# A change to a kernel

A Trainium2 kernel in raw Bass. Each change is traced through the code before it is run; then its result is given, and at the end why.

## The inputs

The reference program's inputs, by name, type and shape:

~~~text
L0_attn_x: float32 [8, 512, 256]
L0_attn_Wqkv_w: float32 [768, 256]
L0_attn_Wqkv_b: float32 [768]
L0_attn_gn_w: float32 [256]
L0_attn_gn_b: float32 [256]
L0_attn_out_w: float32 [256, 256]
L0_attn_out_b: float32 [256]
L0_ffn_gate_w: float32 [8, 256]
L0_ffn_w1: float32 [8, 1024, 256]
L0_ffn_w2: float32 [8, 256, 1024]
L0_ffn_w3: float32 [8, 1024, 256]
L0_c: float32 [8, 256]
L0_wmod: float32 [256, 1536]
~~~

## The kernel

This version passes the check below. Parts that the changes do not touch are left out, as marked.

~~~python
from contextlib import ExitStack
import numpy as np
import concourse.bass as bass
from concourse import mybir
from concourse.alu_op_type import AluOpType as ALU
F32 = mybir.dt.float32
F32R = mybir.dt.float32r
BF16 = mybir.dt.bfloat16
I32 = mybir.dt.int32
U32 = mybir.dt.uint32
ACT = mybir.ActivationFunctionType
AX_X = mybir.AxisListType.X
P = 128
B, S, D = 8, 512, 256
E, F = 8, 1024
HEAD = 8
KH = D // P
NJ = S // P
BLK = 256
NT = BLK // P
NF = F // P
NTF = 512 // P
GAT = 1
SPLIT = 6
RAT = 3
LAG = 3
CAP = B * S + BLK
META = D
TOK, BAT = D + E, D + E + 1
RW = D + E + 2
NOROW = 1 << 20
NCH = F // P
WC = 3 * KH * F // NCH
EPS = 1e-5
JITTER = 2.0 * 0.01
def constants():
    p = np.arange(P)
    parts = {
        "ident": np.eye(P),
        "mask": np.tile(p[:, None] // HEAD == p[None, :] // HEAD, (1, KH)),
# ... lines 41 to 43 left out
        "iota": np.tile(np.arange(E), (P, NJ)),
        "region": np.tile(np.arange(E) * CAP, (P, 1)),
        "token": np.stack([p[:, None] * NJ + np.arange(NJ)[None, :], np.zeros((P, NJ))], 2).reshape(P, 2 * NJ),
        "step": np.tile([S, 1], (P, NJ)),
# ... lines 48 to 54 left out
MODC = {"cT": KH * B, "wmodc": KH * 2 * D}
MODB = {"ob": D, "wmodb": KH * 4 * D}
ATTP = {"wqkv": KH * 3 * D, "bkv": 2 * D, "ow": KH * D, "gate": KH * E, "bq": KH, "gnw": KH, "gnb": KH}
def wait(eng, sem, value):
    if not (isinstance(value, int) and value <= 0):
        eng.wait_ge(sem, value)
def steps(eng, step, first, last, lo, hi):
    for i in range(first, lo):
        step(i, i % 2)
    with eng.Fori(0, (hi - lo + 1) // 2) as m:
        for s in range(2):
            step(m * 2 + (lo + s), (lo + s) % 2)
    for i in range(hi + 1, last + 1):
        step(i, i % 2)
def has(b):
    return not isinstance(b, int) or 0 <= b < B
def blocks_of(v):
    full = ((v >> 1) & 31).with_bounds(min_val=1, max_val=B * S // BLK)
    return full, v & 1, v >> 6
def experts(eng, tab, expert):
    def pair(e, last):
        v = [eng.value_load(tab[0:1, bass.ds(e + half, 1)], min_val=2, max_val=64 * 64 - 1) for half in range(2)]
        for half in range(2):
            expert(e + half, half, not (last and half), *blocks_of(v[half]))
    with eng.Fori(0, E // 2 - 1) as m:
        pair(m * 2, False)
    pair(E - 2, True)
def adaln_moe_kernel(nc, x, modc_in, modb_in, attp, cst, we, out):
    _, CW = constants()
    ctx = ExitStack()
    with ctx:
        def sb(name, shape, dt=F32, stack=ctx):
            return stack.enter_context(nc.sbuf_tensor(name, shape, dt))
        def sem(name):
            return ctx.enter_context(nc.semaphore(name))
        modscr = nc.dram_tensor("modscr", [B, 3 * D], F32, kind="Internal").ap()
        gaoscr = nc.dram_tensor("gaoscr", [2, B, D], F32, kind="Internal").ap()
        gbscr = nc.dram_tensor("gbscr", [B, D], F32, kind="Internal").ap()
        xg = nc.dram_tensor("xg", [E * CAP, RW], F32, kind="Internal").ap()
        C = sb("C", [P, sum(n for _, n in CW.values())])
        whi = [sb("whi0", [P, NCH * WC], F32R), None]
        wlo = [sb("wlo0", [P, NCH * WC], F32R), None]
        raw = sb("raw", [P, NCH * WC])
        base = sb("base", [P, E])
        spare = sb("spare", [P, E])
        tabf = sb("tabf", [P, 4, E])
        tabi = sb("tabi", [P, E], I32)
        tab = sb("tab", [P, 3 * E + 1], I32)
        padt = sb("padt", [P, 1, RW])
        def c(name):
            a, n = CW[name]
            return C[:, a:a + n]
        att = ExitStack()
        X = sb("X", [P, B * NJ * D], stack=att)
        with ExitStack() as first:
            M1 = sb("M1", [P, sum(MODC.values())], stack=first)
            M2 = sb("M2", [P, sum(MODB.values())], stack=first)
        bd = sb("bd", [P, KH, P], stack=att)
        gT = sb("gT", [P, KH, S], stack=att)
        stc = sb("stc", [P, KH, 6], stack=att)
        mvc = sb("mvc", [P, KH, 2], stack=att)
        qT = sb("qT", [P, KH, S], stack=att)
        owg = sb("owg", [P, KH, D], stack=att)
        lgT = sb("lgT", [E, S], stack=att)
        A1 = sb("A1", [P, sum(ATTP.values())], stack=att)
# ... lines 120 to 125 left out
        gaol = sb("gaol", [B, D], F32R, stack=att)
        gao = sb("gao", [2, B, D], F32R, stack=att)
        both = sb("both", [2, P], F32R, stack=att)
        modb = [sb(f"modb{q}", [P, 3, D], stack=att) for q in range(2)]
        xn = sb("xn", [P, NJ, D], stack=att)
# ... lines 131 to 147 left out
        gns = sb("gns", [P, 2, KH], stack=att)
# ... lines 149 to 172 left out
        att.close()
        whi[1] = sb("whi1", [P, NCH * WC], F32R)
        wlo[1] = sb("wlo1", [P, NCH * WC], F32R)
        rows = sb("rows", [P, NT, D])
        meta = sb("meta", [P, NT, RW - D])
# ... lines 178 to 182 left out
        hhi = sb("hhi", [P, NF, BLK], F32R)
        hlo = sb("hlo", [P, NF, BLK], F32R)
        gbr = sb("gbr", [P, NT, D])
        ysb = sb("ysb", [P, NT, D])
        ps = [ctx.enter_context(nc.psum_tensor(f"ps{i}", [P, 512], F32)) for i in range(8)]
        c_ld, mc_ld, mr_ld, a_ld = sem("c_ld"), sem("mc_ld"), sem("mr_ld"), sem("a_ld")
        x_ld = [sem(f"x_ld{n}") for n in range(4)]
        raw_ld = sem("raw_ld")
        mc_exp, mc_sil, mc_ps, mc_v, mc_st, mb_ld = (sem(n) for n in ("mc_exp", "mc_sil", "mc_ps", "mc_v", "mc_st", "mb_ld"))
        ini, held = sem("ini"), sem("held")
        ln1_l, bn1, xn_r = (sem(n) for n in ("ln1_l", "bn1", "xn_r"))
        root_l, root = sem("root_l"), sem("root")
        wq_h, wq_l, hTf_r, hTl_r = (sem(n) for n in ("wq_h", "wq_l", "hTf_r", "hTl_r"))
        t1_ps, hT_r, q_ps, qT_r, kv_ps, kv_r, ktv_ps, bd_r = (
            sem(n) for n in ("t1_ps", "hT_r", "q_ps", "qT_r", "kv_ps", "kv_r", "ktv_ps", "bd_r"))
        c_ps, cs_l, cs_r, g_ps, g_cp, gn_l, gn_r, gT_r, owg_r = (
            sem(n) for n in ("c_ps", "cs_l", "cs_r", "g_ps", "g_cp", "gn_l", "gn_r", "gT_r", "owg_r"))
        gv_l, gv_r = sem("gv_l"), sem("gv_r")
        gao_ld, o_ps, x1_r, x1_st = (sem(n) for n in ("gao_ld", "o_ps", "x1_r", "x1_st"))
        ln2_l, bn2, xn2_r, md_l, h2_r = (sem(n) for n in ("ln2_l", "bn2", "xn2_r", "md_l", "h2_r"))
        t2_ps, h2T_r, lT_ps, lT_r, l_ps, ro_l, dc_r, ex_r, mk_r, r_ps, rp_l, sl_r, scat = (
            sem(n) for n in ("t2_ps", "h2T_r", "lT_ps", "lT_r", "l_ps", "ro_l", "dc_r", "ex_r", "mk_r", "r_ps", "rp_l", "sl_r", "scat"))
        short_r = sem("short_r")
        scat_end = [sem(f"scat_end{n}") for n in range(2)]
        wp_h, wp_l = sem("wp_h"), sem("wp_l")
        tb_l, tab_r, pad_r, pad_st = (sem(n) for n in ("tb_l", "tab_r", "pad_r", "pad_st"))
        row_ld, tp_ps, xh_r, xT_r, gu_ps, sg_r, hf_r, hi_r, hs_r = (
            sem(n) for n in ("row_ld", "tp_ps", "xh_r", "xT_r", "gu_ps", "sg_r", "hf_r", "hi_r", "hs_r"))
        y_ps, y_r, gb_ld, add_st, mt_ld, id_r = (sem(n) for n in ("y_ps", "y_r", "gb_ld", "add_st", "mt_ld", "id_r"))
        def part(tile, table, name):
            at = 0
            for n, w in table.items():
                if n == name:
                    return tile[:, at:at + w]
                at += w
            raise KeyError(name)
# ... lines 219 to 229 left out
        def routed_rows(b, q):
            return h2_last if isinstance(b, int) and b == B - 1 else h2[q]
        def xb(b, off=0, n=NJ * D):
            return X[:, bass.ds(b * (NJ * D) + off, n)]
        def split(ap, **kw):
            return ap.rearrange("p (a b) -> p a b", **kw)
        def flat(tile):
            return tile[:, :, :, :].rearrange("p a b c -> p (a b c)")
        def hold(eng, s, value):
            if not (isinstance(value, int) and value <= 0):
                eng.wait_ge(s, value)
                eng.sem_inc(held, 1)
        def linker(eng, s, b, per, wait_ge=lambda eng, s, v: eng.wait_ge(s, v)):
            n = [0]
            def link(ins):
                n[0] += 1
                assert n[0] <= per
                ins.then_inc(s, 1)
                wait_ge(eng, s, b * per + n[0])
            return link
        def load_chunk(eng, e, n):
            eng.dma_start(raw[:, n * WC:(n + 1) * WC],
                          we[bass.ds(e, 1), :, n * WC:(n + 1) * WC].rearrange("o p n -> (o p) n")).then_inc(raw_ld, 16)
        def slots(b, q):
            return slot_last if isinstance(b, int) and b == B - 1 else slot[q]
        def pad(eng, e):
            first = eng.value_load(tab[0:1, bass.ds(e + 2 * E, 1)], min_val=0, max_val=E * CAP - BLK)
            eng.dma_start(xg[bass.ds(first, BLK), :].rearrange("(p t) d -> p t d", t=NT),
                          padt[:, :, :].broadcast_to([P, NT, RW])).then_inc(pad_st, 16)
        block = ctx.enter_context(nc.Block())
        @block.sync
        def _(sp):
# ... lines 262 to 277 left out
            def load_mod(b, q):
                sp.dma_start(modb[q][:, :, :].rearrange("p a n -> p (a n)"),
                             modscr[bass.ds(b, 1), :].broadcast_to([P, 3 * D])).then_inc(mb_ld, 16)
            load_mod(0, 0)
            sp.dma_start(gao[:, :, :].bitcast(F32), gaoscr).then_inc(gao_ld, 16)
            sp.wait_ge(mb_ld, 16)
            load_mod(1, 1)
            for n in range(NCH):
                load_chunk(sp, 0, n)
            def store(b, q):
                hold(sp, x1_r, b * 2 + 2)
                sp.dma_start(ov[bass.ds(b, 1), :, :].rearrange("o p n -> (o p) n"), xb(b)).then_inc(x1_st, 16)
            def step(b, q):
                hold(sp, mb_ld, b * 16 + 32)
                hold(sp, h2_r, b + 1)
                load_mod(b + 2, q)
                store(b, q)
# ... lines 295 to 297 left out
            def refill(lo, hi):
                for n in range(lo, hi):
                    sp.wait_ge(wp_l, n + 1)
                    load_chunk(sp, 1, n)
            def load_rows(first, g):
                hold(sp, tp_ps, g + 1)
                sp.dma_start(rows[:, :, :], xg[bass.ds(first, BLK), 0:D].rearrange("(t p) d -> p t d", t=NT))\
                  .then_inc(row_ld, 16)
# ... lines 306 to 320 left out
            def expert(e, half, more, full, tail, g0):
# ... lines 322 to 325 left out
                if more:
                    pad(sp, e + 1)
                with sp.If(n > 1):
                    with sp.Fori(1, n) as k:
                        load_rows(e * CAP + k * BLK, g0 + k)
                if more:
# ... lines 332 to 339 left out
        def _(pe):
            pe.wait_ge(mc_ld, 16)
            pe.wait_ge(mc_sil, 3)
            for n, ch in enumerate((1, 0)):
                for h in range(KH):
                    for k in range(KH):
                        mm = pe.matmul(ps[6][:, (n * KH + h) * B:(n * KH + h + 1) * B],
                                       wmodc[:, k, ch * D + h * P:ch * D + (h + 1) * P], sT[:, k, :],
                                       start=(k == 0), stop=(k == KH - 1))
            mm.then_inc(mc_ps, 1)
            pe.wait_ge(c_ld, 16)
            pe.wait_ge(a_ld, 16)
            def step(i, q):
                cur, nxt, prv, old = has(i), has(i + 1), has(i - 1), has(i - 2)
                if nxt:
                    pe.wait_ge(xn_r, i + 2)
                    for h in range(KH):
                        for j in range(NJ):
                            mm = pe.transpose(ps[h][:, j * P:(j + 1) * P], xn[:, j, h * P:(h + 1) * P], ident)
                        mm.then_inc(t1_ps, 1)
                if cur:
                    pe.wait_ge(bd_r, i + 1)
                if old:
                    for k in range(KH):
                        hold(pe, h2T_r, (i - 2) * 2 + k + 1)
                        mm = pe.matmul(ps[6][0:E, :], gate[:, k, :], h2T[:, k, :], start=(k == 0), stop=(k == KH - 1))
                    mm.then_inc(lT_ps, 1)
                if cur:
                    pe.wait_ge(qT_r, i * 2 + 2)
                    wait(pe, x1_r, i * 2)
                    for h in range(KH):
                        pe.matmul(ps[2 + h][:, :], bd[:, h, :], qT[:, h, :], start=True, stop=True).then_inc(c_ps, 1)
                if old:
                    hold(pe, lT_r, i - 1)
                    for j in range(NJ):
                        mm = pe.transpose(ps[6][:, 256 + j * E:256 + (j + 1) * E], lgT[:, j * P:(j + 1) * P],
                                          C[0:E, CW["ident"][0]:CW["ident"][0] + E])
                    mm.then_inc(l_ps, 1)
                if isinstance(i, int) and i == -1:
                    pe.wait_ge(mr_ld, 16)
                    for n, ch in enumerate((2, 4, 3, 5)):
                        for k in range(KH):
                            mm = pe.matmul(ps[2 + n // 2][0:B, n % 2 * D:(n % 2 + 1) * D], sT[:, k, :],
                                           wmodb[:, k, (ch - 2) * D:(ch - 1) * D], start=(k == 0), stop=(k == KH - 1))
                    mm.then_inc(mc_ps, 1)
                    pe.wait_ge(ini, 1)
                    pe.wait_ge(wq_l, 1)
                if nxt:
                    for n, (w, h_) in enumerate(((wqh, hTh), (wql, hTh), (wqh, hTl))):
                        for m in range(KH):
                            for k in range(KH):
                                if m == 0 and h_ is hTl:
                                    pe.wait_ge(hTl_r, (i + 1) * 2 + k + 1)
                                elif m == 0 and n == 0:
                                    pe.wait_ge(hT_r, (i + 1) * 2 + k + 1)
                                mm = pe.matmul(ps[4 + m][:, :], w[:, k, m * P:(m + 1) * P], h_[:, k, :],
                                               start=(n == 0 and k == 0), stop=(n == 2 and k == KH - 1))
                            if n == 2:
                                mm.then_inc(q_ps, 1)
                def ranks():
                    pe.wait_ge(mk_r, i - 1)
                    for j in range(NJ + 1):
                        o = ps[7][:, 64 + j * E:64 + (j + 1) * E]
                        for n in range(min(j + 1, NJ)):
                            mm = pe.matmul(o, trib[:, P:2 * P] if n < j else trib[:, 0:P], mk[:, n * E:(n + 1) * E],
                                           start=(n == 0), stop=(n == min(j, NJ - 1)))
                    mm.then_inc(r_ps, 1)
                def averages():
                    pe.wait_ge(cs_r, i + 1)
                    pe.matmul(ps[6][:, 0:2 * KH], c("avg"), chst[:, :, :].rearrange("p a b -> p (a b)"),
                              start=True, stop=True).then_inc(g_ps, 1)
                if cur and not nxt:
                    averages()
                if old and not nxt:
                    ranks()
                if nxt:
                    for j in range(NJ):
                        if old and j == RAT:
                            ranks()
                        if cur and j == GAT:
                            averages()
                        if j == 0:
                            pe.wait_ge(hTf_r, (i + 1) * 2 + 2)
                        if j >= 2:
                            pe.wait_ge(qT_r, (i + 1) * 2 + j - 1)
                        for n, (h_, w) in enumerate(((hTh, wqh), (hTh, wql), (hTl, wqh))):
                            for k in range(KH):
                                mm = pe.matmul(ps[(0, 1, 4, 5)[j]][:, :], h_[:, k, j * P:(j + 1) * P],
                                               w[:, k, D:3 * D], start=(n == 0 and k == 0), stop=(n == 2 and k == KH - 1))
                        mm.then_inc(kv_ps, 1)
                    wait(pe, g_cp, i + 1)
                    for h in range(KH):
                        for j in range(NJ):
                            if h == 0:
                                pe.wait_ge(kv_r, (i + 1) * NJ + j + 1)
                            mm = pe.matmul(ps[6][:, h * P:(h + 1) * P], kv[:, j, h * P:(h + 1) * P],
                                           kv[:, j, D + h * P:D + (h + 1) * P], start=(j == 0), stop=(j == NJ - 1))
                    mm.then_inc(ktv_ps, 1)
                def project(n):
                    for j in (2 * n, 2 * n + 1):
                        o = ps[2 + n][:, j % 2 * D:(j % 2 + 1) * D]
                        pe.matmul(o, both[:, :], gao[:, bass.ds(i, 1), :], start=True, stop=False)
                        for k in range(KH):
                            mm = pe.matmul(o, gT[:, k, j * P:(j + 1) * P], owg[:, k, :], start=False, stop=(k == KH - 1))
                    mm.then_inc(o_ps, 1)
                if cur:
                    pe.wait_ge(gT_r, i * 2 + 2)
                    pe.wait_ge(owg_r, i + 1)
                    if isinstance(i, int) and i == 0:
                        pe.wait_ge(gao_ld, 16)
                    project(0)
                    project(1)
                if prv:
                    pe.wait_ge(h2_r, i)
                    for h in range(KH):
                        for j in range(NJ):
                            mm = pe.transpose(ps[4 + h][:, j * P:(j + 1) * P], routed_rows(i - 1, 1 - q)[:, j, h * P:(h + 1) * P], ident)
                        mm.then_inc(t2_ps, 1)
            steps(pe, step, -1, B + 1, 2, B - 3)
            def turn(g):
                pe.wait_ge(row_ld, g * 16 + 16)
                for k in range(KH):
                    for t in range(NT):
                        mm = pe.transpose(ps[7][:, k * BLK + t * P:k * BLK + (t + 1) * P], rows[:, t, k * P:(k + 1) * P],
                                          ident)
                mm.then_inc(tp_ps, 1)
            def expert(e, half, more, full, tail, g0):
                hi, lo = whi[half], wlo[half]
                hold(pe, wp_l, (e + 1) * NCH)
                def up(g, f):
                    pe.wait_ge(hf_r, g * NF + f + 1)
                    for n_, o in enumerate((0, BLK)):
                        for a, b_ in ((hi, xhi), (lo, xhi), (hi, xlo)):
                            if f == 0 and n_ == 0 and b_ is xlo:
                                pe.wait_ge(xT_r, g + 1)
                            for k in range(KH):
                                at = (n_ * KH + k) * F + f * P
                                mm = pe.matmul(ps[f % 4][:, o:o + BLK], a[:, at:at + P], b_[:, k, :],
                                               start=(k == 0 and a is hi and b_ is xhi),
                                               stop=(k == KH - 1 and b_ is xlo))
                    mm.then_inc(gu_ps, 1)
                def down(g, f):
                    pe.wait_ge(hs_r, g * NF + f + 1)
                    if f == 0:
                        pe.wait_ge(y_r, g + 1)
                    at = (2 * KH * F) + f * D
                    for t in range(NT):
                        for a, b_ in ((hhi, hi), (hlo, hi), (hhi, lo)):
                            mm = pe.matmul(ps[4 + t][:, 0:D], a[:, f, t * P:(t + 1) * P], b_[:, at:at + D],
                                           start=(f == 0 and a is hhi and b_ is hi),
                                           stop=(f == NF - 1 and b_ is lo))
                    if f == NF - 1:
                        mm.then_inc(y_ps, 1)
                def hidden(g, c_, n):
                    pe.wait_ge(hf_r, g * NF + c_ * NTF + NTF + 4)
                    for j in range(NTF):
                        mm = pe.transpose(ps[2 * c_][:, j * P:(j + 1) * P],
                                          hf[:, 2 * c_ + j // NT, j % NT * P:(j % NT + 1) * P], ident)
                    mm.then_inc(gu_ps, n)
# ... lines 499 to 545 left out
        def _(act):
            act.wait_ge(mc_ld, 16)
            act.activation(sT1[:, :, :], cT, ACT.Exp, scale=-1.0).then_inc(mc_exp, 1)
            def norm(b, dst, w, nth):
                act.wait_ge(root, nth)
                for j in range(NJ):
                    ins = act.activation(dst(j), xb(b, j * D, D), ACT.Identity, bias=nm[:, 1, w, j:j + 1],
                                         scale=rs[:, w, j:j + 1])
                return ins
            def second_norm(b, q):
                rows_ = routed_rows(b, 1 - q)
                norm(b, lambda j: rows_[:, j, 0:D], 0, b + 4).then_inc(xn2_r, 1)
            def first_norm(b):
                wait(act, t1_ps, b * 2)
                norm(b, lambda j: xn[:, j, :], 1, b + 1).then_inc(xn_r, 1)
            def high_weights(dst, chunk):
                act.activation(whi[dst][:, bass.ds(chunk * WC, WC)], raw[:, bass.ds(chunk * WC, WC)], ACT.Copy)\
                    .then_inc(wp_h, 1)
            def high_chunks(chunks):
                act.wait_ge(raw_ld, 16 * NCH)
                for n in chunks:
                    high_weights(0, n)
            def exponents(b):
                act.wait_ge(dc_r, b + 1)
                act.activation(flat(ex), flat(dc), ACT.Exp, scale=-1.0).then_inc(ex_r, 1)
            first_norm(0)
            act.wait_ge(a_ld, 16)
            act.activation(wqh[:, :, :], wqkv, ACT.Copy).then_inc(wq_h, 1)
            act.wait_ge(mc_v, 2)
            def step(i, q):
                cur, nxt, prv, old, nx2 = has(i), has(i + 1), has(i - 1), has(i - 2), has(i + 2)
                last = not nxt
                def keep_logits():
                    act.wait_ge(lT_ps, i - 1)
                    act.activation(lgT[:, :], ps[6][0:E, :], ACT.Copy).then_inc(lT_r, 1)
                if old and not nxt:
                    keep_logits()
                if nxt:
                    hold(act, hTl_r, (i + 1) * 2)
                    for dst, ready in ((hTh, hT_r), (hT, hTf_r)):
                        if old and dst is hT:
                            keep_logits()
                        for h in range(KH):
                            if dst is hTh:
                                hold(act, t1_ps, (i + 1) * 2 + h + 1)
                            act.activation(dst[:, h, :], ps[h][:, :], ACT.Identity, bias=modc[:, 1, h, bass.ds(i + 1, 1)],
                                           scale=modc[:, 0, h, bass.ds(i + 1, 1)]).then_inc(ready, 1)
                if not cur and nx2:
                    first_norm(i + 2)
                if nxt:
                    for m in range(KH):
                        act.wait_ge(q_ps, (i + 1) * 2 + m + 1)
                        act.activation(qT[:, m, :], ps[4 + m][:, :], ACT.Identity, bias=bq[:, m:m + 1]).then_inc(qT_r, 1)
                if old and nxt:
                    exponents(i - 2)
                if prv:
                    if nxt:
                        wait(act, scat, 16 + (i - 2) * 128)
                        second_norm(i - 1, q)
                if cur and nx2:
                    first_norm(i + 2)
                if last and i == B:
                    second_norm(B - 1, q)
                if old and not nxt:
                    exponents(i - 2)
                if last and i == B - 1:
                    high_chunks((0,))
                if last and i == B:
                    high_chunks((3, 4))
                if last and i == B + 1:
                    act.activation(spare[:, 7:8], c("ones")[:, 0:1], ACT.Silu)
                if cur:
                    act.wait_ge(gn_r, i + 1)
                    for h in range(KH):
                        act.activation(gT[:, h, :], ps[2 + h][:, :], ACT.Identity, bias=gns[:, 1, h:h + 1],
                                       scale=gns[:, 0, h:h + 1]).then_inc(gT_r, 1)
                if last and i == B - 1:
                    wait(act, scat, 16 + (i - 2) * 128)
                    second_norm(i - 1, q)
                    high_chunks((1, 2))
                if prv:
                    for h in range(KH):
                        act.wait_ge(t2_ps, (i - 1) * 2 + h + 1)
                        act.activation(h2T[:, h, :], ps[4 + h][:, :], ACT.Copy).then_inc(h2T_r, 1)
                if last and i == B:
                    high_chunks((5, 6, 7))
            steps(act, step, -1, B + 1, 2, B - 3)
            act.wait_ge(sl_r, B)
            def turned(g):
                act.wait_ge(tp_ps, g + 2)
                act.activation(xhi[:, :, :].rearrange("p k n -> p (k n)"), ps[7][:, :], ACT.Copy).then_inc(xh_r, 1)
            turned(0)
            act.wait_ge(tab_r, 1)
            act.wait_ge(x1_st, 16 * B)
            def expert(e, half, more, full, tail, g0):
                def high(g, f):
                    act.wait_ge(hf_r, g * NF + f + 1 + 4)
                    act.activation(hhi[:, f, :], hf[:, f, :], ACT.Copy).then_inc(hi_r, 1)
                def refill(n):
                    if not isinstance(e, int):
                        hold(act, wp_l, (e + 1) * NCH + n + 1)
                        load_chunk(act, e + 2, n)
# ... lines 648 to 666 left out
                    def gate(c_, n, m):
                        act.wait_ge(gu_ps, g * NF + n)
                        act.activation(hf[:, NTF + 2 * c_:NTF + 2 * c_ + 2, :].rearrange("p a b -> p (a b)"), ps[2 * c_][:, :],
                                       ACT.Silu).then_inc(sg_r, m)
                    def high_half(c_, n):
                        act.wait_ge(gu_ps, g * NF + n)
                        act.activation(hhi[:, c_ * NTF:(c_ + 1) * NTF, 0:P], split(ps[2 * c_][:, :], a=NTF), ACT.Copy)\
                            .then_inc(hi_r, NTF)
# ... lines 675 to 687 left out
        def _(dve):
            dve.wait_ge(mc_exp, 1)
            dve.tensor_scalar(sT2[:, :, :], sT1[:, :, :], 1.0, None, ALU.add).then_inc(mc_sil, 1)
            dve.wait_ge(mc_sil, 1)
            dve.reciprocal(sT1[:, :, :], sT2[:, :, :]).then_inc(mc_sil, 1)
            dve.wait_ge(mc_sil, 2)
            dve.tensor_tensor(sT[:, :, :], sT1[:, :, :], cT, ALU.mult).then_inc(mc_sil, 1)
            def layer_stats(b, w, l, taken, out_sem):
                for j in range(NJ):
                    ins = dve.bn_stats(st[:, w, j, :], xb(b, j * D, D))
                ins.then_inc(l, 1)
                hold(dve, root, taken)
                hold(dve, l, b * 2 + 1)
                for j in range(NJ):
                    ins = dve.bn_aggr(mv[:, w, j, :], st[:, w, j, :])
                ins.then_inc(l, 1)
                hold(dve, l, b * 2 + 2)
                dve.tensor_scalar(nm[:, 0, w, :], mv[:, w, :, 0], -1.0, None, ALU.mult).then_inc(out_sem, 1)
            def first_stats(b):
                if isinstance(b, int):
                    dve.wait_ge(x_ld[min(b, 3)], 16)
                layer_stats(b, 1, ln1_l, b, bn1)
            first_stats(0)
            dve.wait_ge(mc_ps, 1)
            dve.tensor_scalar(modc[:, 0, :, :], split(ps[6][:, 0:KH * B], a=KH), 1.0, None, ALU.add).then_inc(mc_v, 1)
            dve.tensor_copy(modc[:, 1, :, :], split(ps[6][:, KH * B:2 * KH * B], a=KH)).then_inc(mc_v, 1)
            dve.wait_ge(c_ld, 16)
# ... lines 715 to 717 left out
            dve.tensor_copy(trib[:, :], C[:, CW["before"][0]:CW["before"][0] + 2 * P]).then_inc(ini, 1)
# ... lines 719 to 723 left out
            dve.wait_ge(wq_h, 1)
            dve.tensor_tensor(wql[:, :, :], wqkv, wqh[:, :, :].bitcast(F32), ALU.subtract).then_inc(wq_l, 1)
            def modulation_rows():
                dve.wait_ge(mc_ps, 2)
# ... lines 728 to 738 left out
                dve.tensor_tensor(modr[:, 4, :], modt[:, 1, 0, :], modt[:, 1, 1, :], ALU.mult)
                dve.tensor_scalar(modr[:, 1, :], ps[2][0:B, D:2 * D], 1.0, None, ALU.add).then_inc(mc_v, 1)
                dve.tensor_copy(modr[:, 2, :], ps[3][0:B, 0:D]).then_inc(mc_v, 1)
                dve.wait_ge(mc_v, 9)
# ... lines 743 to 745 left out
                dve.wait_ge(mc_v, 13)
                dve.tensor_tensor(gaol[:, :], modr[:, 3, :], gaoh[:, :].bitcast(F32), ALU.subtract).then_inc(mc_v, 1)
            def context_stats(i):
                link = linker(dve, cs_l, i, 3, hold)
                for h in range(KH):
                    dve.wait_ge(c_ps, i * 2 + h + 1)
                    ins = dve.bn_stats(stc[:, h, :], ps[2 + h][:, :])
                link(ins)
                for h in range(KH):
                    ins = dve.bn_aggr(mvc[:, h, :], stc[:, h, :])
                link(ins)
                dve.tensor_copy(chst[:, 0, :], mvc[:, :, 0])
                link(dve.tensor_tensor(msq[:, :], mvc[:, :, 0], mvc[:, :, 0], ALU.mult))
                dve.tensor_tensor(chst[:, 1, :], msq[:, :], mvc[:, :, 1], ALU.add).then_inc(cs_r, 1)
            def keep_kv(b, j):
                dve.wait_ge(kv_ps, b * NJ + j + 1)
                dve.tensor_tensor(kv[:, j, :], ps[(0, 1, 4, 5)[j]][:, :], bkv, ALU.add).then_inc(kv_r, 1)
            def keep_logits(b):
                dve.wait_ge(l_ps, b + 1)
                dve.tensor_copy(lg[:, :, :], split(ps[6][:, 256:256 + NJ * E], a=NJ)).then_inc(ro_l, 1)
# ... lines 766 to 779 left out
            def routing(b):
# ... lines 781 to 791 left out
                dve.scalar_tensor_tensor(un[:, 1, :, :], oh[:, 0, :, :], 0.5, un[:, 1, :, :], ALU.is_lt, ALU.mult)
                dve.tensor_tensor(split(mk[:, :], a=NJ), oh[:, 0, :, :], oh[:, 1, :, :], ALU.add).then_inc(mk_r, 1)
            def routed(b, q):
                link = linker(dve, rp_l, b, 4)
# ... lines 796 to 810 left out
                link(dve.tensor_tensor(wt[:, :, :, :].rearrange("p a b c -> p (a b) c"),
                                       oh[:, :, :, :].rearrange("p a b c -> p (a b) c"),
                                       wk[:, :].rearrange("p (n o) -> p n o", o=1).broadcast_to([P, 2 * NJ, E]), ALU.mult))
                dve.tensor_tensor(routed_rows(b, q)[:, :, META:META + E], wt[:, 0, :, :], wt[:, 1, :, :], ALU.add).then_inc(sl_r, 1)
                if isinstance(b, int) and b == B - 3:
                    dve.tensor_scalar(tab[:, 3 * E:3 * E + 1], base[:, 0:1], float(BLK), None, ALU.is_lt).then_inc(short_r, 1)
            def low_weights(dst, chunk, n):
                dve.wait_ge(wp_h, n)
                return dve.tensor_tensor(wlo[dst][:, bass.ds(chunk * WC, WC)], raw[:, bass.ds(chunk * WC, WC)],
                                         whi[dst][:, bass.ds(chunk * WC, WC)].bitcast(F32), ALU.subtract)
            def keep_averages(i):
                dve.wait_ge(g_ps, i + 1)
                dve.tensor_copy(gst[:, :, :].rearrange("p a b -> p (a b)"), ps[6][:, 0:2 * KH]).then_inc(g_cp, 1)
                hold(dve, g_cp, i + 1)
                dve.tensor_tensor(gnt[:, 0, :], gst[:, 0, :], gst[:, 0, :], ALU.mult).then_inc(gv_l, 1)
                hold(dve, gv_l, i + 1)
                dve.scalar_tensor_tensor(gnt[:, 2, :], gst[:, 1, :], EPS, gnt[:, 0, :], ALU.add, ALU.subtract).then_inc(gv_r, 1)
            def low_chunk(n):
                low_weights(0, n, n + 1).then_inc(wp_l, 1)
            def step(i, q):
                cur, nxt, prv, old, nx2 = has(i), has(i + 1), has(i - 1), has(i - 2), has(i + 2)
                last = not nxt
                if prv:
                    layer_stats(i - 1, 0, ln2_l, i + 2 if nxt or i == B - 1 else B + 2, bn2)
                if cur and nx2:
                    first_stats(i + 2)
                if nxt:
                    for h in range(KH):
                        dve.wait_ge(hTf_r, (i + 1) * 2 + h + 1)
                        dve.tensor_tensor(hTl[:, h, :], hT[:, h, :], hTh[:, h, :].bitcast(F32), ALU.subtract).then_inc(hTl_r, 1)
                if isinstance(i, int) and i == -1:
                    first_stats(i + 2)
                    modulation_rows()
                if old:
                    keep_logits(i - 2)
                if cur:
                    context_stats(i)
                if last and cur:
                    keep_averages(i)
                if old:
                    two_best(i - 2)
                if cur and nxt:
                    keep_averages(i)
                if old:
                    routing(i - 2)
                if last and i == B + 1:
                    low_chunk(6)
                if last and i != B:
                    routed(i - 2, q)
                if last and cur:
                    low_chunk(0)
                if nxt:
                    for j in range(NJ):
                        keep_kv(i + 1, j)
                if prv:
                    dve.wait_ge(xn2_r, i)
                    h = routed_rows(i - 1, 1 - q)[:, :, 0:D]
                    dve.tensor_tensor(h, h, modb[1 - q][:, 1:2, :].broadcast_to([P, NJ, D]), ALU.mult).then_inc(md_l, 1)
                if nxt:
                    dve.wait_ge(ktv_ps, i + 2)
                    dve.tensor_tensor(bd[:, :, :].rearrange("p a b -> p (a b)"), ps[6][:, 0:KH * P], c("mask"), ALU.mult)\
                       .then_inc(bd_r, 1)
                if prv:
                    dve.wait_ge(md_l, i)
                    dve.tensor_tensor(h, h, modb[1 - q][:, 2:3, :].broadcast_to([P, NJ, D]), ALU.add).then_inc(h2_r, 1)
                if old and nxt or isinstance(i, int) and i == B:
                    routed(i - 2, q)
                if last and i == B:
                    for n in range(1, 6):
                        low_chunk(n)
                if cur:
                    for n in range(2):
                        dve.wait_ge(o_ps, i * 2 + n + 1)
                        dve.tensor_tensor(xb(i, n * 2 * D, 2 * D), ps[2 + n][:, :], xb(i, n * 2 * D, 2 * D), ALU.add)\
                           .then_inc(x1_r, 1)
                    hold(dve, x1_r, i * 2 + 2)
            steps(dve, step, -1, B + 1, 2, B - 3)
            n_tab = [0]
            def tlink(ins):
                n_tab[0] += 1
                ins.then_inc(tb_l, 1)
                dve.wait_ge(tb_l, n_tab[0])
            dve.tensor_copy(tab[:, 2 * E:3 * E], base[:, :]).then_inc(pad_r, 1)
            tlink(dve.tensor_tensor(tabf[:, 0, :], base[:, :], c("region"), ALU.subtract))
            tlink(dve.tensor_scalar(tabf[:, 1, :], tabf[:, 0, :], float(P - 1), None, ALU.add))
            tlink(dve.tensor_copy(tabi[:, :], tabf[:, 1, :]))
            tlink(dve.tensor_scalar(tab[:, 0:E], tabi[:, :], P.bit_length() - 1, None, ALU.logical_shift_right))
            tlink(dve.tensor_copy(tabf[:, 2, :], tab[:, 0:E]))
            tlink(dve.tensor_scalar(tabf[:, 2, :], tabf[:, 2, :], float(NT), None, ALU.max))
            tlink(dve.tensor_scalar(tabf[:, 1, :], tabf[:, 2, :], float(NT - 1), None, ALU.add))
            tlink(dve.tensor_copy(tabi[:, :], tabf[:, 1, :]))
            tlink(dve.tensor_scalar(tab[:, 0:E], tabi[:, :], NT.bit_length() - 1, None, ALU.logical_shift_right))
            tlink(dve.tensor_copy(tabf[:, 3, :], tab[:, 0:E]))
            tlink(dve.tensor_tensor_scan(tabf[:, 0, :], c("ones")[:, 0:E], tabf[:, 3, :], 0.0, ALU.mult, ALU.add))
            tlink(dve.tensor_tensor(tabf[:, 1, :], tabf[:, 0, :], tabf[:, 3, :], ALU.subtract))
            dve.scalar_tensor_tensor(tab[:, 0:E], tabf[:, 1, :], 64.0, tabf[:, 2, :], ALU.mult, ALU.add).then_inc(tab_r, 1)
            low_chunk(NCH - 1)
            dve.wait_ge(tab_r, 1)
            dve.wait_ge(x1_st, 16 * B)
            def turned(g):
                dve.wait_ge(xh_r, g + 1)
                dve.tensor_tensor(xlo[:, :, :].rearrange("p k n -> p (k n)"), ps[7][:, :],
                                  xhi[:, :, :].rearrange("p k n -> p (k n)").bitcast(F32), ALU.subtract).then_inc(xT_r, 1)
            turned(0)
            def expert(e, half, more, full, tail, g0):
                def low(g, f):
                    dve.wait_ge(hi_r, g * NF + f + 1)
                    dve.tensor_tensor(hlo[:, f, :], hf[:, f, :], hhi[:, f, :].bitcast(F32), ALU.subtract)\
                       .then_inc(hs_r, 1)
# ... lines 920 to 933 left out
                def gated(g, tiles):
                    dve.wait_ge(gb_ld, g * 32 + 32)
                    dve.wait_ge(y_ps, g + 2)
                    for t in range(tiles):
                        ins = dve.scalar_tensor_tensor(ysb[:, t, :], ps[4 + t][:, 0:D], meta[:, t, bass.ds(e, 1)],
                                                       gbr[:, t, :], ALU.mult, ALU.mult)
                    ins.then_inc(y_r, 1)
                def tail_block(g):
                    def mult(c_, n, m):
                        dve.wait_ge(sg_r, g * NF + n)
                        dve.wait_ge(gu_ps, g * NF + m)
                        dve.tensor_tensor(hf[:, 2 * c_:2 * c_ + 2, :].rearrange("p a b -> p (a b)"), ps[2 * c_ + 1][:, :],
                                          hf[:, NTF + 2 * c_:NTF + 2 * c_ + 2, :].rearrange("p a b -> p (a b)"), ALU.mult)\
                           .then_inc(hf_r, NTF)
                    def low_half(c_):
                        dve.wait_ge(hi_r, g * NF + (c_ + 1) * NTF)
                        dve.tensor_tensor(hlo[:, c_ * NTF:(c_ + 1) * NTF, 0:P], split(ps[2 * c_][:, :], a=NTF),
                                          hhi[:, c_ * NTF:(c_ + 1) * NTF, 0:P].bitcast(F32), ALU.subtract).then_inc(hs_r, NTF)
                    mult(0, 1, 2)
                    low_half(0)
# ... lines 954 to 965 left out
        def _(pool):
# ... lines 967 to 971 left out
            def roots(b2, b1, nth):
                w0, w1 = (0 if b2 is not None else 1), (2 if b1 is not None else 1)
                if b2 is not None:
                    hold(pool, bn2, b2 + 1)
                    hold(pool, xn2_r, b2)
                if b1 is not None:
                    hold(pool, bn1, b1 + 1)
                    hold(pool, xn_r, b1)
                pool.tensor_scalar(ve[:, w0:w1, :], mv[:, w0:w1, :, 1], EPS, None, ALU.add).then_inc(root_l, 1)
                hold(pool, root_l, nth * 2 - 1)
                pool.tensor_tensor(rs[:, w0:w1, :], ve[:, w0:w1, :],
                                   c("half").rearrange("p (o j) -> p o j", o=1).broadcast_to([P, w1 - w0, NJ]), ALU.pow)\
                    .then_inc(root_l, 1)
                hold(pool, root_l, nth * 2)
                pool.tensor_tensor(nm[:, 1, w0:w1, :], nm[:, 0, w0:w1, :], rs[:, w0:w1, :], ALU.mult).then_inc(root, 1)
            def group_norm(i):
                link = linker(pool, gn_l, i, 3, hold)
                hold(pool, gv_r, i + 1)
                link(pool.tensor_tensor(gnt[:, 3, :], gnt[:, 2, :], c("half")[:, 0:KH], ALU.pow))
                link(pool.tensor_tensor(gns[:, 0, :], gnt[:, 3, :], gnw, ALU.mult))
                link(pool.tensor_tensor(gnt[:, 4, :], gst[:, 0, :], gns[:, 0, :], ALU.mult))
                pool.tensor_tensor(gns[:, 1, :], gnb, gnt[:, 4, :], ALU.subtract).then_inc(gn_r, 1)
            def scatter(b, q, lo=0, hi=2 * NJ):
                hold(pool, sl_r, b + 1)
                for n in range(lo, hi):
                    pool.indirect_dma_start(xg, bass.IndirectOffsetOnAxis(ap=slots(b, q)[:, n:n + 1], axis=0),
                                            routed_rows(b, q)[:, n % NJ, :], None)\
                        .then_inc(scat_end[b - (B - 2)] if isinstance(b, int) and b >= B - 2 else scat, 16)
            def step(i, q):
                cur, nxt, prv, old, nx2 = has(i), has(i + 1), has(i - 1), has(i - 2), has(i + 2)
                if nx2 or prv and nxt:
                    roots(i - 1 if prv else None, i + 2 if nx2 else None, i + 3)
                if cur:
                    group_norm(i)
                    hold(pool, mb_ld, i * 16 + 16)
                    pool.tensor_tensor(owg[:, :, :], ow, modb[q][:, 0:1, :].broadcast_to([P, KH, D]), ALU.mult)\
                        .then_inc(owg_r, 1)
                if isinstance(i, int) and i == B - 1:
                    roots(i - 1, None, i + 3)
                    pool.wait_ge(scat, 16 + (i - 2) * 128)
                    scatter(i - 2, q, 0, SPLIT)
                    roots(i, None, i + 4)
                    scatter(i - 2, q, SPLIT)
                elif old:
                    scatter(i - 2, q)
            pool.wait_ge(c_ld, 16)
            roots(None, 0, 1)
            pool.wait_ge(a_ld, 16)
            steps(pool, step, -1, B + 1, 2, B - 3)
            pool.wait_ge(tab_r, 1)
            pool.wait_ge(x1_st, 16 * B)
            pool.wait_ge(scat, 16 + 128 * (B - 2))
            for s in scat_end:
                pool.wait_ge(s, 128)
            def weights_of(first):
                pool.dma_start(meta[:, :, :], xg[bass.ds(first, BLK), D:RW].rearrange("(t p) d -> p t d", t=NT))\
                    .then_inc(mt_ld, 16)
            def gates(g):
                hold(pool, mt_ld, g * 16 + 16)
                for t in range(NT):
                    pool.indirect_dma_start(gbr[:, t, :], None, gbscr,
                                            bass.IndirectOffsetOnAxis(ap=meta[:, t, E + 1:E + 2].bitcast(I32), axis=0))\
                        .then_inc(gb_ld, 16)
            def finish(g, following):
# ... lines 1036 to 1040 left out
                for t in range(NT):
                    pool.indirect_dma_start(out, bass.IndirectOffsetOnAxis(ap=rowid[:, t:t + 1], axis=0),
                                            ysb[:, t, :], None, bounds_check=B * S - 1, oob_is_err=False,
                                            compute_op=ALU.add).then_inc(add_st, 16)
                if following is not None:
                    gates(g + 1)
# ... lines 1047 to 1050 left out
            def expert(e, half, more, full, tail, g0):
                n = full + tail
                with pool.If(n > 1):
                    with pool.Fori(1, n) as k:
                        finish(g0 + (k - 1), e * CAP + k * BLK)
                if more:
                    hold(pool, pad_st, e * 16 + 32)
                    finish(g0 + (n - 1), (e + 1) * CAP)
                else:
                    finish(g0 + (n - 1), None)
            experts(pool, tab, expert)
_ORDER = ["x", "wmc", "wmb", "attp", "cst", "we"]
def _halves(a):
    return a.reshape(KH, P, -1).transpose(1, 0, 2).reshape(P, -1)
def kernel(L0_attn_x, L0_attn_Wqkv_w, L0_attn_Wqkv_b, L0_attn_gn_w, L0_attn_gn_b, L0_attn_out_w, L0_attn_out_b,
# ... lines 1066 to 1069 left out
    def rows_of(v):
        return np.broadcast_to(v, (P, v.shape[0]))
# ... lines 1072 to 1091 left out
    args = [nc.dram_tensor(k, arrays[k].shape, F32, kind="ExternalInput").ap() for k in _ORDER]
    out = nc.dram_tensor("out", (B * S, D), F32, kind="ExternalOutput").ap()
# ... lines 1094 to 1097 left out
~~~

## The check

Each version is built for the chip and then run in the instruction-level simulator with its race detector on. The run must end, and the outputs must be finite and agree with the reference within bounds. A version can fail by a data race, a semaphore race, a deadlock, NaN or inf, wrong values, a read of memory that it has not written, or a refusal by the build. The simulator fills memory that was never written with NaN and refuses most reads of bytes that still belong to an earlier tile.

## Change 1, to the kernel above

~~~diff
--- before.py
+++ after.py
@@ -93,6 +93,12 @@
         xg = nc.dram_tensor("xg", [E * CAP, RW], F32, kind="Internal").ap()
         C = sb("C", [P, sum(n for _, n in CW.values())])
         whi = [sb("whi0", [P, NCH * WC], F32R), None]
+        with ExitStack() as late:
+            chunk0 = sb("chunk0", [P, WC], stack=late)
+            gTh = sb("gTh", [P, KH, S], F32R, stack=late)
+            gTl = sb("gTl", [P, KH, S], F32R, stack=late)
+            owgh = sb("owgh", [P, KH, D], F32R, stack=late)
+            owgl = sb("owgl", [P, KH, D], F32R, stack=late)
         wlo = [sb("wlo0", [P, NCH * WC], F32R), None]
         raw = sb("raw", [P, NCH * WC])
         base = sb("base", [P, E])
@@ -195,8 +201,8 @@
         wq_h, wq_l, hTf_r, hTl_r = (sem(n) for n in ("wq_h", "wq_l", "hTf_r", "hTl_r"))
         t1_ps, hT_r, q_ps, qT_r, kv_ps, kv_r, ktv_ps, bd_r = (
             sem(n) for n in ("t1_ps", "hT_r", "q_ps", "qT_r", "kv_ps", "kv_r", "ktv_ps", "bd_r"))
-        c_ps, cs_l, cs_r, g_ps, g_cp, gn_l, gn_r, gT_r, owg_r = (
-            sem(n) for n in ("c_ps", "cs_l", "cs_r", "g_ps", "g_cp", "gn_l", "gn_r", "gT_r", "owg_r"))
+        c_ps, cs_l, cs_r, g_ps, g_cp, gn_l, gn_r, gTh_r, gT_r, gTl_r, owg_r, owh_r, owl_r = (
+            sem(n) for n in ("c_ps", "cs_l", "cs_r", "g_ps", "g_cp", "gn_l", "gn_r", "gTh_r", "gT_r", "gTl_r", "owg_r", "owh_r", "owl_r"))
         gv_l, gv_r = sem("gv_l"), sem("gv_r")
         gao_ld, o_ps, x1_r, x1_st = (sem(n) for n in ("gao_ld", "o_ps", "x1_r", "x1_st"))
         ln2_l, bn2, xn2_r, md_l, h2_r = (sem(n) for n in ("ln2_l", "bn2", "xn2_r", "md_l", "h2_r"))
@@ -435,20 +441,31 @@
                             mm = pe.matmul(ps[6][:, h * P:(h + 1) * P], kv[:, j, h * P:(h + 1) * P],
                                            kv[:, j, D + h * P:D + (h + 1) * P], start=(j == 0), stop=(j == NJ - 1))
                     mm.then_inc(ktv_ps, 1)
-                def project(n):
-                    for j in (2 * n, 2 * n + 1):
-                        o = ps[2 + n][:, j % 2 * D:(j % 2 + 1) * D]
-                        pe.matmul(o, both[:, :], gao[:, bass.ds(i, 1), :], start=True, stop=False)
+                def high_sums(j):
+                    o = ps[2 + j // 2][:, j % 2 * D:(j % 2 + 1) * D]
+                    pe.matmul(o, both[:, :], gao[:, bass.ds(i, 1), :], start=True, stop=False)
+                    for w in (owgh, owgl):
                         for k in range(KH):
-                            mm = pe.matmul(o, gT[:, k, j * P:(j + 1) * P], owg[:, k, :], start=False, stop=(k == KH - 1))
-                    mm.then_inc(o_ps, 1)
+                            pe.matmul(o, gTh[:, k, j * P:(j + 1) * P], w[:, k, :], start=False, stop=False)
+                def low_sums(j):
+                    for k in range(KH):
+                        if j == 0:
+                            pe.wait_ge(gTl_r, i * 2 + k + 1)
+                        mm = pe.matmul(ps[2 + j // 2][:, j % 2 * D:(j % 2 + 1) * D], gTl[:, k, j * P:(j + 1) * P],
+                                       owgh[:, k, :], start=False, stop=(k == KH - 1))
+                    return mm
                 if cur:
-                    pe.wait_ge(gT_r, i * 2 + 2)
-                    pe.wait_ge(owg_r, i + 1)
                     if isinstance(i, int) and i == 0:
                         pe.wait_ge(gao_ld, 16)
-                    project(0)
-                    project(1)
+                    pe.wait_ge(owl_r, i + 1)
+                    pe.wait_ge(gTh_r, i * 2 + 2)
+                    high_sums(0)
+                    high_sums(2)
+                    low_sums(0)
+                    low_sums(2)
+                    for j in (1, 3):
+                        high_sums(j)
+                        low_sums(j).then_inc(o_ps, 1)
                 if prv:
                     pe.wait_ge(h2_r, i)
                     for h in range(KH):
@@ -596,12 +613,21 @@
                     for m in range(KH):
                         act.wait_ge(q_ps, (i + 1) * 2 + m + 1)
                         act.activation(qT[:, m, :], ps[4 + m][:, :], ACT.Identity, bias=bq[:, m:m + 1]).then_inc(qT_r, 1)
+                if cur:
+                    act.wait_ge(owg_r, i + 1)
+                    act.activation(owgh[:, :, :], owg[:, :, :], ACT.Copy).then_inc(owh_r, 1)
                 if old and nxt:
                     exponents(i - 2)
                 if prv:
                     if nxt:
                         wait(act, scat, 16 + (i - 2) * 128)
                         second_norm(i - 1, q)
+                if cur:
+                    act.wait_ge(gn_r, i + 1)
+                    for dst, ready in ((gTh, gTh_r), (gT, gT_r)):
+                        for h in range(KH):
+                            act.activation(dst[:, h, :], ps[2 + h][:, :], ACT.Identity, bias=gns[:, 1, h:h + 1],
+                                           scale=gns[:, 0, h:h + 1]).then_inc(ready, 1)
                 if cur and nx2:
                     first_norm(i + 2)
                 if last and i == B:
@@ -614,11 +640,6 @@
                     high_chunks((3, 4))
                 if last and i == B + 1:
                     act.activation(spare[:, 7:8], c("ones")[:, 0:1], ACT.Silu)
-                if cur:
-                    act.wait_ge(gn_r, i + 1)
-                    for h in range(KH):
-                        act.activation(gT[:, h, :], ps[2 + h][:, :], ACT.Identity, bias=gns[:, 1, h:h + 1],
-                                       scale=gns[:, 0, h:h + 1]).then_inc(gT_r, 1)
                 if last and i == B - 1:
                     wait(act, scat, 16 + (i - 2) * 128)
                     second_norm(i - 1, q)
@@ -866,6 +887,10 @@
                     dve.wait_ge(xn2_r, i)
                     h = routed_rows(i - 1, 1 - q)[:, :, 0:D]
                     dve.tensor_tensor(h, h, modb[1 - q][:, 1:2, :].broadcast_to([P, NJ, D]), ALU.mult).then_inc(md_l, 1)
+                if cur:
+                    for h_ in range(KH):
+                        dve.wait_ge(gT_r, i * 2 + h_ + 1)
+                        dve.tensor_tensor(gTl[:, h_, :], gT[:, h_, :], gTh[:, h_, :].bitcast(F32), ALU.subtract).then_inc(gTl_r, 1)
                 if nxt:
                     dve.wait_ge(ktv_ps, i + 2)
                     dve.tensor_tensor(bd[:, :, :].rearrange("p a b -> p (a b)"), ps[6][:, 0:KH * P], c("mask"), ALU.mult)\
@@ -1002,10 +1027,13 @@
                 if nx2 or prv and nxt:
                     roots(i - 1 if prv else None, i + 2 if nx2 else None, i + 3)
                 if cur:
-                    group_norm(i)
                     hold(pool, mb_ld, i * 16 + 16)
+                    hold(pool, o_ps, i * 2)
                     pool.tensor_tensor(owg[:, :, :], ow, modb[q][:, 0:1, :].broadcast_to([P, KH, D]), ALU.mult)\
                         .then_inc(owg_r, 1)
+                    hold(pool, owh_r, i + 1)
+                    pool.tensor_tensor(owgl[:, :, :], owg[:, :, :], owgh[:, :, :].bitcast(F32), ALU.subtract).then_inc(owl_r, 1)
+                    group_norm(i)
                 if isinstance(i, int) and i == B - 1:
                     roots(i - 1, None, i + 3)
                     pool.wait_ge(scat, 16 + (i - 2) * 128)
~~~

### Trace

1. The hunks in order:
   - SBUF: a short-lived `late` stack between `whi0` and `wlo0` holds `chunk0`, `gTh`, `gTl`, `owgh`, `owgl`.
   - Semaphores: `gTh_r`, `gTl_r`, `owh_r`, `owl_r` are new.
   - PE: `project(n)` becomes `high_sums(j)` and `low_sums(j)` on `ps[2]` and `ps[3]`. The waits on `gT_r` and `owg_r` give way to `owl_r`, `gTh_r` and `gTl_r`.
   - ACT: a copy `owg` -> `owgh` is added. The `gn_r` block moves before `first_norm(i + 2)` and writes `gTh`, then `gT`, both from `ps[2 + h]`.
   - DVE: `gTl = gT - gTh` is added before `bd`.
   - Pool: `owg` now waits for `o_ps`, `owgl` is added, and `group_norm(i)` moves after them.

2. Space and overlay. `WC` = 3*2*1024/8 = 768 floats, 3072 bytes. `wlo0` is 8 chunks, 24576 bytes. With stack allocation, `late` takes 3072 + 4096 + 4096 + 2048 + 2048 = 15360 bytes from where `wlo0` starts. `chunk0` covers chunk 0, and the four used tiles cover chunks 1 to 4 exactly. They end inside `wlo0`, so the footprint does not grow.

3. Does `low_chunk` overwrite live tiles? At i = 7, `low_chunk(0)` writes only chunk 0, which lies under the unused `chunk0`. `low_chunk(1)` to `low_chunk(5)` come at i = 8. Before that, DVE ends step 7 with `dve.wait_ge(o_ps, i * 2 + n + 1)`, up to 16. The sixteenth increment is on the final `low_sums(3)` matmul. The Trainium skill's TensorE page states that matmuls start and complete in program order, so all PE reads of the four tiles are over. Their writers precede those reads through `gTh_r`, `gTl_r` and `owl_r`. The overlay closes.

4. Operands. `gTh`, `gTl`, `owgh` and `owgl` are F32R and are written as such by ACT, DVE and Pool. The subtractions read the high part through `.bitcast(F32)`. Pool touches only SBUF here. The matmul shapes are 128x128 by 128x256, and each output is 1 KiB, half a bank. Each new tile has a writer before its first reader.

5. Accumulation groups. `ps[2]` columns 0:256 are opened by `high_sums(0)`, and `ps[3]` columns 0:256 by `high_sums(2)`. Each is finished by its `low_sums` before `high_sums(1)` or `high_sums(3)` issues `start=True` in the same bank. Clearing the bank's bits then harms no open group, since finished data stays. The sum is bias + 2*2 high products + 2 low products. The second `o_ps` comes after j = 3, whose bank `ps[3]` also holds j = 2. The first comes after j = 1, with j = 0 done. This part is sound.

6. Reuse across trips. For trip i, Pool does `hold(pool, o_ps, i * 2)` before `owg`: at i = 0 it is skipped, at i = 3 it needs 6, at i = 7 it needs 14. ACT's `owgh` follows `owg_r`, and Pool's `owgl` follows `owh_r`. `group_norm` comes later still, so ACT's `gn_r` wait also implies that PE finished with the old `gTh` and `gTl`. DVE's `gTl` follows `gT_r`, and so inherits that order. Old `gT` was read by DVE in step i-1 before DVE reached the `gv_r` increment of step i, on which Pool's group norm depends. No reuse fault appears.

7. Can the moved waits form a cycle? In middle step 3, ACT waits for `owg_r` 4. Pool first needs `roots(2, 5, 6)`: `bn2` 3 and `bn1` 6 come from the start of DVE step 3, while `xn2_r` 2 and `xn_r` 5 come from ACT step 2. `o_ps` 6 is from PE step 2. Pool then needs `owh_r` 4, which ACT gives directly after `owg_r`.
   `group_norm(3)` needs `gv_r` 4, hence PE's `g_ps`, which is issued at j = 1 after `hTf_r` and `cs_r`. ACT supplies `hTf_r` before it waits on `owg_r`. At i = 7, DVE needs `xn2_r` 7 before `gTl`. ACT's `second_norm(6)` comes after its `gT` writes but does not wait for `gTl`. No cycle shows in the printed lines.

8. PSUM at the projection. In trip 0, `c_ps` reaches 2 when the context values are in `ps[2]` and `ps[3]`. ACT then runs, after `gn_r` 1:
   - `gTh[:, 0, :]` from `ps[2]`, `gTh_r` = 1
   - `gTh[:, 1, :]` from `ps[3]`, `gTh_r` = 2
   - `gT[:, 0, :]` from `ps[2]`, `gT_r` = 1
   - `gT[:, 1, :]` from `ps[3]`, `gT_r` = 2

   PE runs `pe.wait_ge(owl_r, i + 1)` and `pe.wait_ge(gTh_r, i * 2 + 2)`, then `high_sums(0)`. Its first instruction is `pe.matmul(o, both[:, :], ..., start=True, stop=False)` with `o` = `ps[2][:, 0:256]`. Which wait holds this write behind the third and fourth ACT reads?

9. Candidates tested for i = 0:
   - `gTh_r` 2 is met after the second activation, before both `gT` reads.
   - `owl_r` is raised by Pool before `group_norm`, hence before any of the four.
   - The earlier PE waits for the next item (`hT_r`, `hTl_r`, `qT_r`) come from ACT instructions ahead of this block, or from DVE work fed by them.
   - `kv_r` comes from DVE's `keep_kv`, ahead of the new `dve.wait_ge(gT_r, ...)`.
   - `g_cp` precedes `gn_r`.
   - `gTl_r` would cover `gT_r`, but it is waited for only in `low_sums(0)`, after `high_sums(0)` and `high_sums(2)` have been issued into both banks.

   None orders it. The removed `pe.wait_ge(gT_r, i * 2 + 2)` was the line that did.

10. The same holds for a middle trip, 3 (`gTh_r` 8, while `gT_r` may still be 6), and for the last, 7 (`gTh_r` 16, `gT_r` 14). When `gTh_r` is the last wait met, PE starts as ACT begins `gT[:, 0, :]` over all 512 columns of `ps[2]`. The Trainium skill's PSUM page calls a TensorE write and a ScalarE read of one bank and quadrant at once a collision. Beyond that, `gT` could read projection partial sums and spoil `gTl`.

11. Weighing. The overlay, the accumulation groups, buffer reuse and the wait graph close. The unordered pair is PE's `high_sums` write to `ps[2]`/`ps[3]` against ACT's second pass reading the same banks. It exists in every trip, first at i = 0. Wrong values would be only a consequence, seen later than the race. Some lines of the kernel are left out, but the PE and ACT lines between these accesses are printed. The forecast is a data race on PSUM.

Verdict before the run: it fails with a data race (chance of passing: 4 in 100).

### Result

The version failed with a data race.

~~~text
PsumBankConflict: PSUM bank conflict (core 0): PE WRITE(ps2) and the earlier Activation READ(ps2) both use PSUM bank 2, partitions 0-31, and nothing orders them: the earlier instruction is Activation instruction #26 and engine PE is only synchronized with Activation instructions through #25.
Prior Instruction I-2853 : ACT Activation out=[dt.float32@gT_set:[[1024, 128], [1, 512]]] in=[dt.float32@ps2_set:[[512, 128], [1, 512]], dt.float32@gns_set+2:[[4, 128], [1, 1]], dt.float32@gns_set:[[4, 128], [1, 1]], 0] func=ActivationFunctionType.Identity  update:S[gT_r]++1
Current Instruction I-731 :  PE Matmult wait:S[gTh_r]>=2 out=[dt.float32@ps2_set:[[512, 128], [1, 256]]] in=[dt.float32r@gao_set:[[2048, 2], [1, 256]], dt.float32r@both_set:[[128, 2], [1, 128]]] start_tensor_calc=True stop_tensor_calc=False tile_size=(32, 128) tile_position=(0, 0) 
~~~

## Trying a fix

Steps 8 and 9 found it. I-731, waiting only for `gTh_r` 2, is the bias matmul of `high_sums(0)` in trip 0; I-2853, Activation #26, is the `gT` read of `ps[2]`. #25 is the second `gTh` write. Each bank's opening needs its own `gT_r` count.

~~~diff
--- before.py
+++ after.py
@@ -460,5 +460,7 @@
                     pe.wait_ge(owl_r, i + 1)
                     pe.wait_ge(gTh_r, i * 2 + 2)
+                    pe.wait_ge(gT_r, i * 2 + 1)
                     high_sums(0)
+                    pe.wait_ge(gT_r, i * 2 + 2)
                     high_sums(2)
                     low_sums(0)
~~~

Count `i * 2 + 1` puts ACT's last read of `ps[2]` before `high_sums(0)`, and `i * 2 + 2` puts that of `ps[3]` before `high_sums(2)`, in every trip. The high sums still need not wait for `gTl`. ACT raises `gT_r` directly after `gTh_r`, with no wait between, so no new cycle arises. The remaining risk is a second fault, in reordered ACT or Pool work or left-out lines, hidden by this early stop. Chance of passing: 85 in 100.

The patched version passed the check.

The pass confirms that the two `gT_r` waits order both of ACT's `gT` reads before PE opens the banks, and the check finds no second fault behind the first; the patched version was not run on a chip. It cures the fault. Given up is the overlap of `high_sums(0)` with the `gT` read of `ps[2]` and of `high_sums(2)` with that of `ps[3]`; the overlap with DVE's `gTl` work stays possible. The two counts are not the only cure: a single wait for `gT_r` at `i * 2 + 2` before `high_sums(0)` would cover both banks. The separate counts only let PE open `ps[2]` without waiting for the `gT` read of `ps[3]`.

## Why change 1 failed

The rule comes from the message and the Trainium skill's PSUM page: two engines may not use one bank and quadrant with nothing ordering them. Before the change, `pe.wait_ge(gT_r, i * 2 + 2)` stood ahead of every projection write and covered ACT's only pass over these banks. A chip could give wrong results too if the two accesses overlap: the page reports `PSUM_COLLISION` with wrong read data, and a late read could fetch projection sums (not run).

The trace in hindsight. The forecast was right. Steps 8 and 9 decided it, and they hold. Recounted: 15360 bytes in `late`, `o_ps` 6 and 14, `roots(2, 5, 6)`, `gTh_r` 8 and 16 all agree with the code. The patched version keeps the overlay, the moved Pool order and the new waits, so the simulator has no objection to the doubts closed in steps 2, 3, 6 and 7. The failing run stopped in the first trip, so it did not show the fault of step 10 in the middle and last trips. The PE and ACT step functions, which carry the finding, are printed in full.

To carry over. When a change adds a read of a PSUM bank, as here where one ready semaphore was split into two, check that the next writer of that bank on another engine is ordered after the last read, directly or through a chain of waits, and that this order holds before the first write and not only before a later operand.
